# A change to a kernel

A Trainium2 kernel in Tile for eight cores. Each change is traced through the code before it is run; then its result is given, and at the end why.

## The inputs

From the reference program:

~~~python
kernel_name = 'mk_xattn_ffn_d1_seqx_r4_d0751e'
~~~

The reference program's inputs, by name, type and shape, before any split over the cores:

~~~text
x: bfloat16 [16, 256, 256]
ctx_1024: bfloat16 [16, 256, 256]
L0_ffn_gate_w: bfloat16 [8, 256]
L0_ffn_gate_b: bfloat16 [8]
L0_ffn_w1: bfloat16 [8, 1024, 256]
L0_ffn_b1: bfloat16 [8, 1024]
L0_ffn_w2: bfloat16 [8, 256, 1024]
L0_ffn_b2: bfloat16 [8, 256]
~~~

## The kernel

This version passes the check below.

~~~python
import math
import concourse.bass as bass
from concourse import mybir
from concourse.kernels.custom_comms.operand import get_peer_info
from concourse.libnrt import ArmIdentity, PhysicalAddress
bf = mybir.dt.bfloat16
f32 = mybir.dt.float32
f16 = mybir.dt.float16
i32 = mybir.dt.int32
u32 = mybir.dt.uint32
A = mybir.AluOpType
AF = mybir.ActivationFunctionType
AX = mybir.AxisListType
ET = mybir.EngineType
GROUPS = [list(range(8))]
MASK = -1.0e18
EPS = 1e-5
C = 32
ES = 128
XCENG = "VVVV"
RELU = "SSSSSSSS SSSSSSSS SSSSSSSS SSSSSSSS".split()
ORDER = """
LNa:1 LNa:0 LNb:1 LNb:0 LNa:2 LNs:1 XC:0 LNa:3 VT:2 QK:0,1 GCa: QK:0,3 LNs:0 LNb:2 QK:0,2 QKs:0,3 GCb: GCd: LNb:3 QK:0,0
LNs:3 XC:3 QKs:0,2 QK:3,3 QK:3,1 VT:3 QKs:0,0 VT:1 QKs:0,1 QK:3,0 VT:0 QK:3,2 QKs:3,3 LNs:2 MX:0 XC:2 EXp:0 QK:2,0
QKs:3,1 QK:2,1 QK:2,3 EXs:0 QKs:3,2 QKs:3,0 AV:0,2 AV:0,1 WT2p:0 AV:0,3 GCt: WT2p:1 MX:3 WT2s:0 DNa:0 EXp:3 AVs:0,3
AV:0,0 DNb:0 QK:2,2 EXs:3 AVs:0,2 GCc: WT2s:1 DNa:3 AV:3,1 AVs:0,0 AVs:0,1 AV:3,2 WBp: WT1p:1 X1a:0 DNb:3 QKs:2,3 X1b:0
WT1s:1 AV:3,3 R1t:0 QKs:2,1 AV:3,0 R1c:0 BNa:0 QKs:2,2 WBs: BNb:0 R1l:0 XC:1 RS:0 QK:1,0 QKs:2,0 QK:1,2 AVs:3,3 Z:0
R2a:0 MX:2 AVs:3,2 QK:1,3 AVs:3,1 EXp:2 QK:1,1 R2b:0 AVs:3,0 WT1p:0 R2c:0 EXs:2 R2d:0 X1a:3 QKs:1,3 R2e:0 WT1s:0 AV:2,2
AV:2,1 X1b:3 RK:0 QKs:1,1 R2f:0 QKs:1,0 R2g:0 R2h:0 R1t:3 AV:2,3 DP:0 QKs:1,2 BNa:3 DPc:0 AVs:2,3 AV:2,0 MX:1 R1c:3 DS:0
BNb:3 AVs:2,2 R2i:0 DNa:2 RS:3 PTm:0 EXp:1 DNb:2 AVs:2,0 NPC: AVs:2,1 EXs:1 R1l:3 X1a:2 AV:1,1 L1:0,0 PTs:0 R2a:3 L1:0,1
X1b:2 RL:0,0 L1:0,2 R2b:3 AV:1,3 RL:0,1 L1:0,3 Z:3 RL:0,2 L1:0,4 R2c:3 R2d:3 AVs:1,3 R2e:3 RL:0,4 DNa:1 RK:3 RL:0,3
L1:0,5 BNa:2 PTc:0 AVs:1,1 AV:1,2 RL:0,5 L1:0,6 R1t:2 DNb:1 BNb:2 R2f:3 RL:0,6 L1:0,7 R2g:3 AVs:1,2 R1c:2 R2h:3 R2i:3
RL:0,7 AV:1,0 DP:3 PTm:3 AVs:1,0 DPc:3 L2:0,1 X1a:1 PTs:3 X1b:1 DS:3 RS:2 R1l:2 BNa:1 Z:2 YC:0,1 R1t:1 L1:3,0 R2a:2
R1c:1 R2b:2 L1:3,1 R2c:2 R1l:1 R2d:2 PTc:3 RL:3,1 R2e:2 BNb:1 L1:3,2 RS:1 RK:2 L1:3,3 R2f:2 L2:0,0 RL:3,2 R2g:2 R2a:1
Z:1 R2i:2 RL:3,0 R2b:1 R2c:1 RL:3,3 R2h:2 R2d:1 L1:3,4 YC:0,0 DP:2 RL:3,4 L1:3,5 R2e:1 RT:0 DPc:2 RK:1 L1:3,6 R2f:1
RL:3,5 R2g:1 L1:3,7 DS:2 R2i:1 R2h:1 RL:3,6 PTm:1 CB:0 RL:3,7 DP:1 PTs:1 CBv:0 L1:2,0 DPc:1 L1:2,1 GA:0 L2:3,0 DS:1
RL:2,1 PTc:1 RL:2,0 L1:2,2 YC:3,0 L1:2,3 L1:2,4 L2:3,1 RL:2,4 RL:2,3 RL:2,2 PTm:2 L1:2,5 YC:3,1 PTs:2 L1:2,6 RL:2,5 RT:3
L1:2,7 PTc:2 RL:2,6 L1:1,0 RL:2,7 L1:1,1 RL:1,0 L1:1,2 RL:1,1 CB:3 RL:1,2 L1:1,3 CBv:3 L1:1,4 L1:1,5 GA:3 L2:2,0 RL:1,5
RL:1,4 RL:1,3 L1:1,6 YC:2,0 L1:1,7 RL:1,6 L2:2,1 RL:1,7 L2:1,0 YC:2,1 RT:2 L2:1,1 YC:1,0 YC:1,1 CB:2 CBv:2 RT:1 GA:2
CB:1 CBv:1 GA:1
"""
PHYS = {ArmIdentity(k, n=128).logical: k for k in range(128)}
def eight(mask, rank):
    bits = [b for b in range(16) if mask >> b & 1]
    bits = bits[-8:] if rank % 2 else bits[:8]
    return sum(1 << b for b in bits)
def input_shard_spec():
    s = ("core_a", "core_b", "hbm")
    return {"x": (s, None, None), "ctx_1024": (s, None, None)}
def kernel(tc, ins, outs):
    nc = tc.nc
    with (
        tc.sbuf_pool(name="cst", bufs=1) as cst,
        tc.sbuf_pool(name="wk", bufs=4) as wk,
        tc.psum_pool(name="pa", bufs=2) as pa,
        tc.psum_pool(name="pm", bufs=1) as pm,
        tc.psum_pool(name="pf", bufs=3) as pf,
        tc.psum_pool(name="py", bufs=2) as py,
    ):
        rcv = [cst.tile([128, 8, 2, C], bf, name=f"rcv{t}") for t in range(4)]
        yR = [cst.tile([128, 2, 256], bf, name=f"yR{t}") for t in range(4)]
        ev = [cst.tile([128, 8, 256], bf, name=f"ev{t}") for t in range(4)]
        shared = [t[:] for t in rcv + yR + ev]
        with (
            tc.collective(replica_groups=GROUPS, shared_outs=shared, sems=12) as cc,
            tc.manual_schedule(engines={ET.PE, ET.DVE, ET.Activation, ET.Pool, ET.SP}),
        ):
            body(tc, nc, ins, outs, cst, wk, pa, pm, pf, py, cc, rcv, yR, ev)
def body(tc, nc, ins, outs, cst, wk, pa, pm, pf, py, cc, rcv, yR, ev):
    V, G, S, T, Y = nc.vector, nc.gpsimd, nc.scalar, nc.tensor, nc.sync
    x_d = ins["x"].rearrange("a b d -> (a b) d").rearrange("(p j) d -> p j d", p=128)
    c_d = ins["ctx_1024"].rearrange("a b d -> (a b) d").rearrange("(p j) d -> p j d", p=128)
    w1_d, w2_d, b1_d, b2_d = (ins["L0_ffn_" + n] for n in ("w1", "w2", "b1", "b2"))
    gw_d, gb_d = ins["L0_ffn_gate_w"], ins["L0_ffn_gate_b"]
    out_d = outs[0].rearrange("a b d -> (a b) d").rearrange("(r p j) d -> p r j d", r=8, p=128)
    nc.scalar.preload_act_table_set("natural_log_exp_and_others")
    xs = cst.tile([128, 4, 256], bf, name="xs")
    cs = cst.tile([128, 4, 256], bf, name="cs")
    gw_n = cst.tile([8, 256], bf, name="gw_n")
    gb_b = cst.tile([128, 8], bf, name="gb_b")
    Y.dma_start(out=xs[:, 0:2], in_=x_d[:, 0:2])
    S.dma_start(out=cs[:, 0:2], in_=c_d[:, 0:2])
    Y.dma_start(out=gw_n[:], in_=gw_d[:, :])
    Y.dma_start(out=xs[:, 2:4], in_=x_d[:, 2:4])
    S.dma_start(out=cs[:, 2:4], in_=c_d[:, 2:4])
    Y.dma_start(out=gb_b[:], in_=gb_d[:].unsqueeze(0).to_broadcast([128, 8]))
    W1n = cst.tile([128, 8, 256], bf, name="W1n")
    W2n = cst.tile([128, 2, 1024], bf, name="W2n")
    b1n = cst.tile([8, 128], bf, name="b1n")
    b2n = cst.tile([128, 256], bf, name="b2n")
    pid = Y.partition_id()
    Y.dma_start(out=W1n[:], in_=w1_d[bass.ds(pid, 1), :, :].rearrange("a (c p) d -> p (a c) d", p=128))
    Y.dma_start(out=W2n[:], in_=w2_d[bass.ds(pid, 1), :, :].rearrange("a (c p) d -> p (a c) d", p=128))
    Y.dma_start(out=b1n[:], in_=b1_d[bass.ds(pid, 1), :].rearrange("a (c p) -> (a c) p", p=128))
    Y.dma_start(out=b2n[:], in_=b2_d[bass.ds(pid, 1), :].to_broadcast([128, 256]))
    idb = cst.tile([128, 128], bf, name="idb")
    msk = cst.tile([128, 16, 16], bf, name="msk")
    ones_b = cst.tile([128, 128], bf, name="ones_b")
    tri = cst.tile([128, 128], bf, name="tri")
    idh = cst.tile([128, 128], f16, name="idh")
    idf = cst.tile([128, 128], f32, name="idf")
    io8 = cst.tile([128, 8], f32, name="io8")
    ioS = cst.tile([128, 8, C], f16, name="ioS")
    eC = cst.tile([1, 8], bf, name="eC")
    zb = cst.tile([128, 512], bf, name="zb")
    epsc = cst.tile([128, 2], f32, name="epsc")
    pi = cst.tile([128, 2], i32, name="pi")
    pf_ = cst.tile([128, 2], f32, name="pf_")
    npc = cst.tile([128, 1], f32, name="npc")
    gb = cst.tile([128, 8], f32, name="gb")
    V.memset(epsc[:, 0:1], EPS)
    V.memset(epsc[:, 1:2], math.log(0.25))
    V.memset(zb[:], 0.0)
    V.memset(ones_b[:], 1.0)
    V.memset(msk[:], 0.0)
    G.affine_select(out=idb[:], in_=ones_b[:], pattern=[[-1, 128]], compare_op=A.is_equal, fill=0.0,
                    base=0, channel_multiplier=1)
    G.affine_select(out=msk[:], in_=msk[:], pattern=[[1, 16], [-1, 16]], compare_op=A.is_ge, fill=MASK,
                    base=0, channel_multiplier=0)
    G.affine_select(out=tri[:], in_=ones_b[:], pattern=[[1, 128]], compare_op=A.is_ge, fill=0.0,
                    base=0, channel_multiplier=-1)
    G.iota(io8[:], [[1, 8]], base=0, channel_multiplier=0, allow_small_or_imprecise_dtypes=True)
    G.iota(eC[:], [[ES, 8]], base=0, channel_multiplier=0, allow_small_or_imprecise_dtypes=True)
    G.iota(pi[:, 0:1], [[1, 1]], base=0, channel_multiplier=1)
    G.iota(ioS[:], [[ES, 8], [1, C]], base=1, channel_multiplier=0, allow_small_or_imprecise_dtypes=True)
    V.tensor_copy(out=idf[:], in_=idb[:])
    V.tensor_copy(out=idh[:], in_=idb[:])
    small = pm.tile([128, 512], f32, name="small")
    def warm(n):
        w = pf.tile([128, 512], f32, tag="f", name="warm")
        for _ in range(n):
            T.matmul(w[:], idb[:], zb[:], start=True, stop=True)
    gT = cst.tile([128, 2, 8], f32, name="gT")
    gwf = cst.tile([8, 256], f32, name="gwf")
    gsum = cst.tile([8, 2], f32, name="gsum")
    gwc = cst.tile([8, 256], f32, name="gwc")
    def GCa():
        S.activation(out=gwf[:], in_=gw_n[:], func=AF.Identity, accum_out=gsum[:, 0:1])
    def GCb():
        S.mul(gsum[:, 1:2], gsum[:, 0:1], -1.0 / 256)
    def GCd():
        S.activation(out=gwc[:], in_=gwf[:], func=AF.Identity, bias=gsum[:, 1:2])
    def GCt():
        for dc in range(2):
            T.transpose(small[:, 480 + dc * 8:488 + dc * 8], gwc[:, dc * 128:dc * 128 + 128], idf[0:8, 0:8])
    def GCc():
        S.copy(out=gT[:].rearrange("p a b -> p (a b)"), in_=small[:, 480:496])
    def NPC():
        V.tensor_scalar(out=pi[:, 1:2], in0=pi[:, 0:1], scalar1=4, scalar2=None, op0=A.arith_shift_right)
        V.tensor_copy(out=pf_[:], in_=pi[:])
        V.tensor_scalar(out=npc[:], in0=pf_[:, 1:2], scalar1=float(16 - ES), scalar2=pf_[:, 0:1], op0=A.mult, op1=A.subtract)
        V.tensor_scalar(out=npc[:], in0=npc[:], scalar1=-1.0, scalar2=None, op0=A.add)
    vt = cst.tile([128, 4, 16, 16], bf, name="vt")
    xc = cst.tile([128, 4, 256], bf, name="xc")
    QB = [(4 * b, 4 * b + 4, 4 * b + 4) for b in range(4)]
    XCE = [{"V": V, "G": G}[c] for c in XCENG]
    class H:
        pass
    st = [H() for _ in range(4)]
    def new(t, name, shape, dt):
        a = wk.tile(shape, dt, tag=name, name=name)
        setattr(st[t], name, a)
        return a
    def LNa(t):
        V.bn_stats(out=new(t, "bs", [128, 6], f32)[:], in_=xs[:, t, :])
    def LNb(t):
        V.bn_aggr(out=new(t, "mv", [128, 2], f32)[:], in_=st[t].bs[:])
    def XC(t):
        XCE[t].tensor_scalar(out=xc[:, t], in0=xs[:, t], scalar1=st[t].mv[:, 0:1], scalar2=None, op0=A.subtract)
    def LNs(t):
        lv = new(t, "lv", [128, 1], f32)
        rq = new(t, "rq", [128, 1], f32)
        S.activation(out=lv[:], in_=st[t].mv[:, 1:2], func=AF.Ln, bias=epsc[:, 0:1])
        S.activation(out=rq[:], in_=lv[:], func=AF.Exp, scale=-0.5, bias=epsc[:, 1:2])
    def VT(t):
        S.copy(out=vt[:, t].rearrange("p d k -> p k d"), in_=cs[:, t, :].rearrange("p (k d) -> p k d", d=16))
    def QK(t, b):
        q0, q1, nk = QB[b]
        p = new(t, f"pq{b}", [128, 4, nk, 16], bf)
        qv = xc[:, t, :].rearrange("p (q d) -> p q d", d=16)
        kv = cs[:, t, :].rearrange("p (k d) -> p k d", d=16)
        (G if b == 1 else V).tensor_tensor(
            out=p[:], in0=qv[:, q0:q1, :].unsqueeze(2).to_broadcast([128, 4, nk, 16]),
            in1=kv[:, 0:nk, :].unsqueeze(1).to_broadcast([128, 4, nk, 16]), op=A.mult)
    def QKs(t, b):
        q0, q1, nk = QB[b]
        if b == 3:
            st[t].sp = pa.tile([128, 512], f32, tag="a", name="sp")[:, 0:256]
            T.matmul(st[t].sp, idb[:], msk[:].rearrange("p q k -> p (q k)"), start=True, stop=True)
        sv = st[t].sp.rearrange("p (q k) -> p q k", k=16)
        for d in range(16):
            T.matmul(sv[:, q0:q1, 0:nk], idb[:], getattr(st[t], f"pq{b}")[:, :, :, d], start=False, stop=d == 15, skip_group_check=True)
    def MX(t):
        ngm = new(t, "ngm", [128, 16], bf)
        V.tensor_reduce(out=ngm[:], in_=st[t].sp.rearrange("p (q k) -> p q k", k=16), axis=AX.X, op=A.max, negate=True)
    def EXp(t):
        T.matmul(st[t].sp.rearrange("p (q k) -> p q k", k=16), idb[:], st[t].ngm[:].unsqueeze(2).to_broadcast([128, 16, 16]),
                 start=False, stop=True, skip_group_check=True)
    def EXs(t):
        E = new(t, "E", [128, 16, 16], bf)
        S.activation(out=E[:].rearrange("p q k -> p (q k)"), in_=st[t].sp, func=AF.Exp, scale=st[t].rq[:])
    def DNa(t):
        V.tensor_reduce(out=new(t, "dn", [128, 16], f32)[:], in_=st[t].E[:], axis=AX.X, op=A.add)
    def DNb(t):
        V.reciprocal(out=new(t, "ri", [128, 16], f32)[:], in_=st[t].dn[:])
    def AV(t, b):
        q0, q1, nk = QB[b]
        p = new(t, f"pv{b}", [128, 4, 16, nk], bf)
        (G if b == 1 else V).tensor_tensor(
            out=p[:], in0=st[t].E[:, q0:q1, 0:nk].unsqueeze(2).to_broadcast([128, 4, 16, nk]),
            in1=vt[:, t, :, 0:nk].unsqueeze(1).to_broadcast([128, 4, 16, nk]), op=A.mult)
    def AVs(t, b):
        q0, q1, nk = QB[b]
        if b == 3:
            st[t].op = pa.tile([128, 512], f32, tag="a", name="op")[:, 0:256]
        ov = st[t].op.rearrange("p (q d) -> p q d", d=16)
        for k in range(nk):
            T.matmul(ov[:, q0:q1, :], idb[:], getattr(st[t], f"pv{b}")[:, :, :, k], start=b == 3 and k == 0, stop=k == nk - 1,
                     skip_group_check=True)
    x1 = [cst.tile([128, 256], f32, name=f"x1_{t}") for t in range(4)]
    def X1a(t):
        on = new(t, "on", [128, 256], f32)
        V.tensor_tensor(out=on[:].rearrange("p (q d) -> p q d", d=16), in0=st[t].op.rearrange("p (q d) -> p q d", d=16),
                        in1=st[t].ri[:].unsqueeze(2).to_broadcast([128, 16, 16]), op=A.mult)
    def X1b(t):
        V.tensor_tensor(out=x1[t][:], in0=st[t].on[:], in1=xs[:, t], op=A.add)
    def R1t(t):
        st[t].xt = pf.tile([128, 512], f32, tag="f", name="xt")
        for dc in range(2):
            T.transpose(st[t].xt[:, dc * 128:dc * 128 + 128], x1[t][:, dc * 128:dc * 128 + 128], idf[:])
    def R1c(t):
        x1T = new(t, "x1T", [128, 2, 128], f32)
        S.copy(out=x1T[:].rearrange("p a b -> p (a b)"), in_=st[t].xt[:, 0:256])
    def R1l(t):
        for dc in range(2):
            T.matmul(small[:, 64 + 8 * t:72 + 8 * t], st[t].x1T[:, dc, :], gT[:, dc, :], start=dc == 0, stop=dc == 1)
    def BNa(t):
        V.bn_stats(out=new(t, "bs2", [128, 6], f32)[:], in_=x1[t][:])
    def BNb(t):
        V.bn_aggr(out=new(t, "mv2", [128, 2], f32)[:], in_=st[t].bs2[:])
    def RS(t):
        lv = new(t, "lv2", [128, 1], f32)
        r = new(t, "r2", [128, 1], f32)
        S.activation(out=lv[:], in_=st[t].mv2[:, 1:2], func=AF.Ln, bias=epsc[:, 0:1])
        S.activation(out=r[:], in_=lv[:], func=AF.Exp, scale=-0.5)
    def R2a(t):
        V.scalar_tensor_tensor(out=new(t, "l1", [128, 8], f32)[:], in0=small[:, 64 + 8 * t:72 + 8 * t], scalar=st[t].r2[:], in1=gb[:],
                               op0=A.mult, op1=A.add)
    def R2b(t):
        V.max(out=new(t, "mx", [128, 8], f32)[:], in_=st[t].l1[:])
    def R2c(t):
        V.max_index(out=new(t, "ix", [128, 8], u32)[:], in_max=st[t].mx[:], in_values=st[t].l1[:])
    def R2d(t):
        V.tensor_copy(out=new(t, "ixf", [128, 1], f32)[:], in_=st[t].ix[:, 0:1])
    def R2e(t):
        V.tensor_scalar(out=new(t, "oh", [128, 8], bf)[:], in0=io8[:], scalar1=st[t].ixf[:], scalar2=None, op0=A.is_equal)
    def RK(t):
        rk = small[:, 96 + 8 * t:104 + 8 * t]
        T.matmul(rk, ones_b[0:1, :], eC[:], start=True, stop=True)
        T.matmul(rk, tri[:], st[t].oh[:], start=False, stop=True, skip_group_check=True)
    def R2f(t):
        V.tensor_tensor(out=new(t, "jr", [128, 8], f32)[:], in0=small[:, 96 + 8 * t:104 + 8 * t], in1=st[t].oh[:], op=A.mult)
    def R2g(t):
        V.tensor_reduce(out=new(t, "sl", [128, 1], f32)[:], in_=st[t].jr[:], axis=AX.X, op=A.add)
    def R2h(t):
        V.tensor_scalar(out=new(t, "pmx", [128, 8 * C], bf)[:], in0=ioS[:].rearrange("p e c -> p (e c)"), scalar1=st[t].sl[:],
                        scalar2=None, op0=A.is_equal)
    def R2i(t):
        V.tensor_copy(out=new(t, "s16", [128, 1], f16)[:], in_=st[t].sl[:])
    def Z(t):
        z = new(t, "z", [128, 256], bf)
        G.tensor_scalar(out=z[:], in0=x1[t][:], scalar1=st[t].mv2[:, 0:1], scalar2=st[t].r2[:], op0=A.subtract, op1=A.mult)
    def DP(t):
        st[t].xp = pf.tile([128, 512], f32, tag="f", name="xp")
        for dc in range(2):
            T.matmul(st[t].xp[:, dc * 256:dc * 256 + 256], st[t].z[:, dc * 128:dc * 128 + 128], st[t].pmx[:], start=True, stop=True)
    def DPc(t):
        snd = new(t, "snd", [128, 8, 2, C], bf)
        S.copy(out=snd[:].rearrange("p e a c -> p a e c"), in_=st[t].xp[:].rearrange("p (a e c) -> p a e c", a=2, c=C))
    def DS(t):
        inc = cc.remote_dma_broadcast_einops(rcv[t][:].rearrange("p r a c -> p r (a c)"), st[t].snd[:].rearrange("p s a c -> p s (a c)"),
                                             remote_sem=cc.sems[t], rearrange="R p S f -> S p R f")
        cc.wait_inc(cc.sems[t], inc, acquire=[rcv[t][:]])
    PT = [cst.tile([128, 2, 128], bf, name=f"PT{t}") for t in range(4)]
    def PTm(t):
        st[t].sr = pf.tile([128, 512], f32, tag="f", name="sr")
        T.matmul(st[t].sr[:, 0:128], st[t].s16[:].to_broadcast([128, 128]), idh[:], start=True, stop=True)
    def PTs(t):
        S.activation(out=new(t, "srw", [128, 128], f16)[:], in_=st[t].sr[:, 0:128], func=AF.Identity, bias=npc[:, 0:1])
    def PTc(t):
        for b in range(2):
            G.tensor_scalar(out=PT[t][:, b, :], in0=st[t].srw[:], scalar1=16.0 * b, scalar2=None, op0=A.is_equal)
    w1T = cst.tile([128, 2, 1024], bf, name="w1T")
    w2T = cst.tile([128, 8, 256], bf, name="w2T")
    b1T = cst.tile([128, 8], f32, name="b1T")
    pws = {}
    def WT1p(dc):
        pw = pws["1", dc] = pf.tile([128, 8, 128], bf, tag="f", name="pw")
        for hc in range(8):
            T.transpose(pw[:, hc, :], W1n[:, hc, dc * 128:dc * 128 + 128], idb[:])
    def WT1s(dc):
        S.copy(out=w1T[:, dc, :], in_=pws["1", dc][:].rearrange("p a b -> p (a b)"))
    def WT2p(q):
        pw = pws["2", q] = pf.tile([128, 4, 2, 128], bf, tag="f", name="pw2")
        for hc in range(4):
            for dc in range(2):
                T.transpose(pw[:, hc, dc, :], W2n[:, dc, (4 * q + hc) * 128:(4 * q + hc) * 128 + 128], idb[:])
    def WT2s(q):
        S.copy(out=w2T[:, 4 * q:4 * q + 4, :].rearrange("p a b -> p (a b)"), in_=pws["2", q][:].rearrange("p a b c -> p (a b c)"))
    def WBp():
        pws["b"] = pf.tile([128, 1024], bf, tag="f", name="pb")
        T.transpose(pws["b"][:, 0:8], b1n[:], idb[0:8, 0:8])
    def WBs():
        S.copy(out=b1T[:], in_=pws["b"][:, 0:8])
    def L1(t, hc):
        hp = st[t].__dict__.setdefault("hp", {})
        hp[hc] = pf.tile([128, 512], f32, tag="f", name="hp")[:, 0:256]
        for dc in range(2):
            mv = rcv[t][:, :, dc, :].rearrange("p r (b c) -> p b r c", c=16)
            T.matmul(hp[hc], w1T[:, dc, hc * 128:hc * 128 + 128], mv, start=dc == 0, stop=dc == 1)
    def RL(t, hc):
        if not hasattr(st[t], "hT"):
            new(t, "hT", [128, 8, 256], bf)
        hT, hp = st[t].hT, st[t].hp[hc]
        if RELU[t][hc] == "S":
            S.activation(out=hT[:, hc, :], in_=hp, func=AF.Relu, bias=b1T[:, hc:hc + 1])
        else:
            V.tensor_scalar(out=hT[:, hc, :], in0=hp, scalar1=b1T[:, hc:hc + 1], scalar2=0.0, op0=A.add, op1=A.max)
    def L2(t, b):
        yp = st[t].__dict__.setdefault("yp", {})
        yp[b] = py.tile([128, 512], f32, tag="y", name="yp")[:, 0:256]
        for hc in range(8):
            T.matmul(yp[b], st[t].hT[:, hc, b * 128:b * 128 + 128], w2T[:, hc, :], start=hc == 0, stop=hc == 7)
    def YC(t, b):
        if not hasattr(st[t], "yS"):
            new(t, "yS", [128, 2, 256], bf)
        V.tensor_tensor(out=st[t].yS[:, b, :], in0=st[t].yp[b], in1=b2n[:], op=A.add)
    def RT(t):
        sem = cc.sems[4 + t]
        inc = cc.remote_dma_broadcast_einops(yR[t][:], st[t].yS[:], remote_sem=sem, rearrange="R (S c) b f -> S (R c) b f")
        cc.wait_inc(sem, inc, acquire=[yR[t][:]])
    def CB(t):
        fp = st[t].fp = py.tile([128, 512], f32, tag="y", name="fp")[:, 0:256]
        for b in range(2):
            T.matmul(fp, PT[t][:, b, :], yR[t][:, b, :], start=b == 0, stop=b == 1)
    def CBv(t):
        V.tensor_tensor(out=new(t, "mine", [128, 256], bf)[:], in0=st[t].fp, in1=x1[t][:], op=A.add)
    def GA(t):
        sem = cc.sems[8 + t]
        for arm in tc.SwitchCoreId([ET.Pool], n=128):
            rank = arm.logical % 8
            dst = PhysicalAddress.from_phys(PHYS[arm.logical - rank])
            info = get_peer_info(arm.pa, dst)
            cc.remote_dma(ev[t][:, rank, :], st[t].mine[:], remote_sem=sem, pid=info.peer_pid,
                          routing_id=info.peer_routing_id, dma_engine_mask=eight(info.peer_dma_mask, rank))
            if rank == 0:
                cc.wait_inc(sem, 64, acquire=[ev[t][:]])
        with tc.If(pid == 0):
            Y.dma_start(out=out_d[:, :, t, :], in_=ev[t][:])
    fns = dict(locals())
    warm(7)
    G.tensor_copy(out=gb[:], in_=gb_b[:])
    for name in ORDER.split():
        fn, args = name.split(":")
        fns[fn](*map(int, filter(None, args.split(","))))
~~~

## The check

Each version is built for the chip and then run in the instruction-level simulator with its race detector on. The run must end, and the outputs must be finite and agree with the reference within bounds. A version can fail by a data race, a semaphore race, a deadlock, NaN or inf, wrong values, a read of memory that it has not written, or a refusal by the build. The simulator fills memory that was never written with NaN and refuses most reads of bytes that still belong to an earlier tile. Tile gives a tile its slot at its first write; tiles of one tag take their slots in the order in which the code first writes them, while other ready work may be reordered; a deadlock over slots is found when the kernel is built.

## Change 1, to the kernel above

~~~diff
--- before.py
+++ after.py
@@ -20,24 +20,24 @@
 XCENG = "VVVV"
 RELU = "SSSSSSSS SSSSSSSS SSSSSSSS SSSSSSSS".split()
 ORDER = """
-LNa:1 LNa:0 LNb:1 LNb:0 LNa:2 LNs:1 XC:0 LNa:3 VT:2 QK:0,1 GCa: QK:0,3 LNs:0 LNb:2 QK:0,2 QKs:0,3 GCb: GCd: LNb:3 QK:0,0
-LNs:3 XC:3 QKs:0,2 QK:3,3 QK:3,1 VT:3 QKs:0,0 VT:1 QKs:0,1 QK:3,0 VT:0 QK:3,2 QKs:3,3 LNs:2 MX:0 XC:2 EXp:0 QK:2,0
-QKs:3,1 QK:2,1 QK:2,3 EXs:0 QKs:3,2 QKs:3,0 AV:0,2 AV:0,1 WT2p:0 AV:0,3 GCt: WT2p:1 MX:3 WT2s:0 DNa:0 EXp:3 AVs:0,3
-AV:0,0 DNb:0 QK:2,2 EXs:3 AVs:0,2 GCc: WT2s:1 DNa:3 AV:3,1 AVs:0,0 AVs:0,1 AV:3,2 WBp: WT1p:1 X1a:0 DNb:3 QKs:2,3 X1b:0
-WT1s:1 AV:3,3 R1t:0 QKs:2,1 AV:3,0 R1c:0 BNa:0 QKs:2,2 WBs: BNb:0 R1l:0 XC:1 RS:0 QK:1,0 QKs:2,0 QK:1,2 AVs:3,3 Z:0
-R2a:0 MX:2 AVs:3,2 QK:1,3 AVs:3,1 EXp:2 QK:1,1 R2b:0 AVs:3,0 WT1p:0 R2c:0 EXs:2 R2d:0 X1a:3 QKs:1,3 R2e:0 WT1s:0 AV:2,2
-AV:2,1 X1b:3 RK:0 QKs:1,1 R2f:0 QKs:1,0 R2g:0 R2h:0 R1t:3 AV:2,3 DP:0 QKs:1,2 BNa:3 DPc:0 AVs:2,3 AV:2,0 MX:1 R1c:3 DS:0
-BNb:3 AVs:2,2 R2i:0 DNa:2 RS:3 PTm:0 EXp:1 DNb:2 AVs:2,0 NPC: AVs:2,1 EXs:1 R1l:3 X1a:2 AV:1,1 L1:0,0 PTs:0 R2a:3 L1:0,1
-X1b:2 RL:0,0 L1:0,2 R2b:3 AV:1,3 RL:0,1 L1:0,3 Z:3 RL:0,2 L1:0,4 R2c:3 R2d:3 AVs:1,3 R2e:3 RL:0,4 DNa:1 RK:3 RL:0,3
-L1:0,5 BNa:2 PTc:0 AVs:1,1 AV:1,2 RL:0,5 L1:0,6 R1t:2 DNb:1 BNb:2 R2f:3 RL:0,6 L1:0,7 R2g:3 AVs:1,2 R1c:2 R2h:3 R2i:3
-RL:0,7 AV:1,0 DP:3 PTm:3 AVs:1,0 DPc:3 L2:0,1 X1a:1 PTs:3 X1b:1 DS:3 RS:2 R1l:2 BNa:1 Z:2 YC:0,1 R1t:1 L1:3,0 R2a:2
-R1c:1 R2b:2 L1:3,1 R2c:2 R1l:1 R2d:2 PTc:3 RL:3,1 R2e:2 BNb:1 L1:3,2 RS:1 RK:2 L1:3,3 R2f:2 L2:0,0 RL:3,2 R2g:2 R2a:1
-Z:1 R2i:2 RL:3,0 R2b:1 R2c:1 RL:3,3 R2h:2 R2d:1 L1:3,4 YC:0,0 DP:2 RL:3,4 L1:3,5 R2e:1 RT:0 DPc:2 RK:1 L1:3,6 R2f:1
-RL:3,5 R2g:1 L1:3,7 DS:2 R2i:1 R2h:1 RL:3,6 PTm:1 CB:0 RL:3,7 DP:1 PTs:1 CBv:0 L1:2,0 DPc:1 L1:2,1 GA:0 L2:3,0 DS:1
-RL:2,1 PTc:1 RL:2,0 L1:2,2 YC:3,0 L1:2,3 L1:2,4 L2:3,1 RL:2,4 RL:2,3 RL:2,2 PTm:2 L1:2,5 YC:3,1 PTs:2 L1:2,6 RL:2,5 RT:3
-L1:2,7 PTc:2 RL:2,6 L1:1,0 RL:2,7 L1:1,1 RL:1,0 L1:1,2 RL:1,1 CB:3 RL:1,2 L1:1,3 CBv:3 L1:1,4 L1:1,5 GA:3 L2:2,0 RL:1,5
-RL:1,4 RL:1,3 L1:1,6 YC:2,0 L1:1,7 RL:1,6 L2:2,1 RL:1,7 L2:1,0 YC:2,1 RT:2 L2:1,1 YC:1,0 YC:1,1 CB:2 CBv:2 RT:1 GA:2
-CB:1 CBv:1 GA:1
+PZ:0 PZ:2 PZ:3 PZ:1 LNa:1 LNa:0 LNb:1 LNb:0 XC:1 XC:0 GCa: QK:0,3 QK:0,1 VT:3 GCb: QK:0,0 GCd: QKs:0,3 QK:0,2 LNs:0
+QK:1,1 LNa:2 GCt: QKs:0,2 VT:2 QK:1,3 GCc: VT:1 QKs:0,1 QK:1,2 LNs:1 QKs:1,3 LNb:2 VT:0 MX:0 LNs:2 QK:1,0 EXp:0 XC:2
+QKs:1,2 QK:2,3 EXs:0 QKs:1,1 AV:0,1 AV:0,0 WT1p:0 AV:0,2 WT2p:1 AV:0,3 WT1s:0 QK:2,1 DNa:0 AVs:0,3 QK:2,0 WT2s:1 MX:1
+AVs:0,2 QK:2,2 AVs:0,0 AVs:0,1 DNb:0 LNa:3 WBp: EXp:1 X1a:0 WT2p:0 WBs: EXs:1 LNb:3 X1b:0 WT1p:1 AV:1,1 XC:3 BNa:0 R1t:0
+QK:3,2 QKs:2,3 R1c:0 BNb:0 AV:1,3 QK:3,1 R1l:0 RS:0 QKs:2,1 AV:1,2 WT1s:1 R2a:0 AVs:1,3 Z:0 QK:3,0 AV:1,0 LNs:3 R2b:0
+AVs:1,2 DNa:1 WT2s:0 R2c:0 AVs:1,1 DNb:1 R2d:0 AVs:1,0 R2e:0 QKs:2,2 X1a:1 RK:0 R2f:0 X1b:1 R2g:0 MX:2 R1t:1 R2h:0 R2i:0
+R1c:1 QK:3,3 DP:0 PTm:0 R1l:1 DPc:0 BNa:1 EXp:2 QKs:3,3 BNb:1 NPC: EXs:2 DS:0 RS:1 QKs:3,2 AV:2,1 AV:2,2 PTs:0 QKs:3,1
+R2a:1 AV:2,0 R2b:1 L1:0,0 R2c:1 MX:3 Z:1 L1:0,1 RL:0,0 R2d:1 AV:2,3 L1:0,2 RL:0,1 EXp:3 L1:0,3 RL:0,2 R2e:1 DNa:2 L1:0,4
+PTc:0 EXs:3 RK:1 AVs:2,3 RL:0,4 R2f:1 R2g:1 L1:0,5 R2h:1 AV:3,1 AVs:2,2 AV:3,3 RL:0,5 DP:1 RL:0,3 AV:3,2 AVs:2,1 DPc:1
+L1:0,6 DNb:2 DNa:3 AVs:2,0 L1:0,7 RL:0,6 AVs:3,3 DS:1 DNb:3 R2i:1 X1a:2 RL:0,7 AV:3,0 PTm:1 AVs:3,1 X1b:2 PTs:1 AVs:3,2
+BNa:2 PTc:1 AVs:3,0 R1t:2 X1a:3 L1:1,0 R1c:2 L1:1,1 X1b:3 RL:1,0 R1l:2 BNb:2 BNa:3 RS:2 R1t:3 BNb:3 L1:1,2 RS:3 L2:0,0
+R2a:2 Z:2 R2b:2 R1c:3 R2c:2 RL:1,2 R2d:2 R2e:2 RL:1,1 L1:1,3 Z:3 YC:0,0 RK:2 R1l:3 RL:1,3 R2f:2 R2g:2 L1:1,4 R2h:2
+L1:1,5 R2a:3 RL:1,4 DP:2 R2b:3 RL:1,5 R2c:3 R2i:2 L1:1,6 R2d:3 R2e:3 L1:1,7 RL:1,6 RK:3 L2:0,1 DPc:2 R2f:3 FBa: R2g:3
+RL:1,7 R2h:3 DS:2 R2i:3 PTm:2 DP:3 YC:0,1 PTs:2 FBb: L2:1,1 DPc:3 FBc: RT:0 PTc:2 L1:2,0 YC:1,1 PTm:3 L1:2,1 DS:3 PTs:3
+FB: RL:2,1 PTc:3 L1:2,2 RL:2,0 CB:0 RL:2,2 L1:2,3 CBv:0 L1:2,4 L2:1,0 GA:0 RL:2,4 RL:2,3 L1:2,5 YC:1,0 L1:2,6 RL:2,5
+L1:2,7 RT:1 RL:2,6 L1:3,0 RL:2,7 L1:3,1 RL:3,0 L1:3,2 RL:3,1 CB:1 RL:3,2 L1:3,3 CBv:1 L1:3,4 L1:3,5 GA:1 L2:2,0 RL:3,5
+RL:3,4 RL:3,3 L1:3,6 YC:2,0 L1:3,7 RL:3,6 L2:2,1 RL:3,7 L2:3,1 YC:2,1 RT:2 L2:3,0 YC:3,1 YC:3,0 CB:2 CBv:2 RT:3 GA:2
+CB:3 CBv:3 GA:3
 """
 PHYS = {ArmIdentity(k, n=128).logical: k for k in range(128)}
 def eight(mask, rank):
@@ -107,6 +107,10 @@
     pi = cst.tile([128, 2], i32, name="pi")
     pf_ = cst.tile([128, 2], f32, name="pf_")
     npc = cst.tile([128, 1], f32, name="npc")
+    thr = cst.tile([128, 8], f32, name="thr")
+    jra = cst.tile([128, 4, 8], f32, name="jra")
+    ovo = cst.tile([128, 4, 8], bf, name="ovo")
+    fbi = cst.tile([1, 1], i32, name="fbi")
     gb = cst.tile([128, 8], f32, name="gb")
     V.memset(epsc[:, 0:1], EPS)
     V.memset(epsc[:, 1:2], math.log(0.25))
@@ -121,6 +125,7 @@
                     base=0, channel_multiplier=-1)
     G.iota(io8[:], [[1, 8]], base=0, channel_multiplier=0, allow_small_or_imprecise_dtypes=True)
     G.iota(eC[:], [[ES, 8]], base=0, channel_multiplier=0, allow_small_or_imprecise_dtypes=True)
+    G.iota(thr[:], [[ES, 8]], base=C, channel_multiplier=0, allow_small_or_imprecise_dtypes=True)
     G.iota(pi[:, 0:1], [[1, 1]], base=0, channel_multiplier=1)
     G.iota(ioS[:], [[ES, 8], [1, C]], base=1, channel_multiplier=0, allow_small_or_imprecise_dtypes=True)
     V.tensor_copy(out=idf[:], in_=idb[:])
@@ -174,22 +179,33 @@
         S.activation(out=rq[:], in_=lv[:], func=AF.Exp, scale=-0.5, bias=epsc[:, 1:2])
     def VT(t):
         S.copy(out=vt[:, t].rearrange("p d k -> p k d"), in_=cs[:, t, :].rearrange("p (k d) -> p k d", d=16))
+    pq01 = [cst.tile([128, 8, 8, 16], bf, name=f"pq01_{t}") for t in range(4)]
+    def PZ(t):
+        V.memset(pq01[t][:, 0:4, 4:8, :], 0.0)
     def QK(t, b):
         q0, q1, nk = QB[b]
-        p = new(t, f"pq{b}", [128, 4, nk, 16], bf)
+        p = new(t, f"pq{b}", [128, 4, nk, 16], bf)[:] if b > 1 else pq01[t][:, q0:q1, 0:nk, :]
         qv = xc[:, t, :].rearrange("p (q d) -> p q d", d=16)
         kv = cs[:, t, :].rearrange("p (k d) -> p k d", d=16)
         (G if b == 1 else V).tensor_tensor(
-            out=p[:], in0=qv[:, q0:q1, :].unsqueeze(2).to_broadcast([128, 4, nk, 16]),
+            out=p, in0=qv[:, q0:q1, :].unsqueeze(2).to_broadcast([128, 4, nk, 16]),
             in1=kv[:, 0:nk, :].unsqueeze(1).to_broadcast([128, 4, nk, 16]), op=A.mult)
+    def pqt(t, b):
+        return pq01[t] if b == 1 else getattr(st[t], f"pq{b}")
+    def PQ(t, b):
+        n = {1: [128, 8, 8, 8], 2: [128, 4, 12, 8], 3: [128, 4, 16, 8]}[b]
+        p = pqt(t, b)
+        V.tensor_tensor(out=new(t, f"pr{b}", n, bf)[:], in0=p[:, :, :, 0:8], in1=p[:, :, :, 8:16], op=A.add)
     def QKs(t, b):
-        q0, q1, nk = QB[b]
+        q0, q1, nk = QB[b] if b > 1 else (0, 8, 8)
         if b == 3:
             st[t].sp = pa.tile([128, 512], f32, tag="a", name="sp")[:, 0:256]
             T.matmul(st[t].sp, idb[:], msk[:].rearrange("p q k -> p (q k)"), start=True, stop=True)
         sv = st[t].sp.rearrange("p (q k) -> p q k", k=16)
-        for d in range(16):
-            T.matmul(sv[:, q0:q1, 0:nk], idb[:], getattr(st[t], f"pq{b}")[:, :, :, d], start=False, stop=d == 15, skip_group_check=True)
+        half = hasattr(st[t], f"pr{b}")
+        src, n = (getattr(st[t], f"pr{b}"), 8) if half else (pqt(t, b), 16)
+        for d in range(n):
+            T.matmul(sv[:, q0:q1, 0:nk], idb[:], src[:, :, :, d], start=False, stop=d == n - 1, skip_group_check=True)
     def MX(t):
         ngm = new(t, "ngm", [128, 16], bf)
         V.tensor_reduce(out=ngm[:], in_=st[t].sp.rearrange("p (q k) -> p q k", k=16), axis=AX.X, op=A.max, negate=True)
@@ -209,13 +225,19 @@
         (G if b == 1 else V).tensor_tensor(
             out=p[:], in0=st[t].E[:, q0:q1, 0:nk].unsqueeze(2).to_broadcast([128, 4, 16, nk]),
             in1=vt[:, t, :, 0:nk].unsqueeze(1).to_broadcast([128, 4, 16, nk]), op=A.mult)
+    def PV(t, b):
+        q0, q1, nk = QB[b]
+        p = getattr(st[t], f"pv{b}")
+        V.tensor_tensor(out=new(t, f"ps{b}", [128, 4, 16, nk // 2], bf)[:], in0=p[:, :, :, 0:nk // 2], in1=p[:, :, :, nk // 2:nk], op=A.add)
     def AVs(t, b):
         q0, q1, nk = QB[b]
+        half = hasattr(st[t], f"ps{b}")
+        src, nk = (getattr(st[t], f"ps{b}"), nk // 2) if half else (getattr(st[t], f"pv{b}"), nk)
         if b == 3:
             st[t].op = pa.tile([128, 512], f32, tag="a", name="op")[:, 0:256]
         ov = st[t].op.rearrange("p (q d) -> p q d", d=16)
         for k in range(nk):
-            T.matmul(ov[:, q0:q1, :], idb[:], getattr(st[t], f"pv{b}")[:, :, :, k], start=b == 3 and k == 0, stop=k == nk - 1,
+            T.matmul(ov[:, q0:q1, :], idb[:], src[:, :, :, k], start=b == 3 and k == 0, stop=k == nk - 1,
                      skip_group_check=True)
     x1 = [cst.tile([128, 256], f32, name=f"x1_{t}") for t in range(4)]
     def X1a(t):
@@ -259,9 +281,9 @@
         T.matmul(rk, ones_b[0:1, :], eC[:], start=True, stop=True)
         T.matmul(rk, tri[:], st[t].oh[:], start=False, stop=True, skip_group_check=True)
     def R2f(t):
-        V.tensor_tensor(out=new(t, "jr", [128, 8], f32)[:], in0=small[:, 96 + 8 * t:104 + 8 * t], in1=st[t].oh[:], op=A.mult)
+        V.tensor_tensor(out=jra[:, t, :], in0=small[:, 96 + 8 * t:104 + 8 * t], in1=st[t].oh[:], op=A.mult)
     def R2g(t):
-        V.tensor_reduce(out=new(t, "sl", [128, 1], f32)[:], in_=st[t].jr[:], axis=AX.X, op=A.add)
+        V.tensor_reduce(out=new(t, "sl", [128, 1], f32)[:], in_=jra[:, t, :], axis=AX.X, op=A.add)
     def R2h(t):
         V.tensor_scalar(out=new(t, "pmx", [128, 8 * C], bf)[:], in0=ioS[:].rearrange("p e c -> p (e c)"), scalar1=st[t].sl[:],
                         scalar2=None, op0=A.is_equal)
@@ -290,6 +312,60 @@
     def PTc(t):
         for b in range(2):
             G.tensor_scalar(out=PT[t][:, b, :], in0=st[t].srw[:], scalar1=16.0 * b, scalar2=None, op0=A.is_equal)
+    def FBa():
+        V.tensor_tensor(out=ovo[:], in0=jra[:], in1=thr[:].unsqueeze(1).to_broadcast([128, 4, 8]), op=A.is_gt)
+    def FBb():
+        T.matmul(small[0:1, 128:160], ones_b[:, 0:1], ovo[:].rearrange("p t e -> p (t e)"), start=True, stop=True)
+    def FBc():
+        with nc.allow_low_precision(reason="a count up to 512"):
+            V.tensor_reduce(out=fbi[:], in_=small[0:1, 128:160], axis=AX.X, op=A.add)
+    def FB():
+        n = nc.values_load(fbi[0:1, 0:1], engines=(ET.PE, ET.Activation, ET.DVE, ET.SP), min_val=0, max_val=512)
+        with tc.If(n > 0):
+            zT = cst.tile([128, 2, 512], bf, name="fzT")
+            uT = cst.tile([128, 2, 1024], bf, name="fuT")
+            vT = cst.tile([128, 8, 256], bf, name="fvT")
+            hT = cst.tile([128, 8, 512], bf, name="fhT")
+            cT = cst.tile([128, 8], f32, name="fcT")
+            for dc in range(2):
+                p = pf.tile([128, 1024], bf, tag="f", name="fz")
+                for t in range(4):
+                    T.transpose(p[:, t * 128:t * 128 + 128], st[t].z[:, dc * 128:dc * 128 + 128], idb[:])
+                S.copy(out=zT[:, dc, :], in_=p[:, 0:512])
+            for e in range(8):
+                Y.dma_start(out=W1n[:], in_=w1_d[e].rearrange("(c p) d -> p c d", p=128))
+                Y.dma_start(out=W2n[:], in_=w2_d[e].rearrange("(c p) d -> p c d", p=128))
+                Y.dma_start(out=b1n[:], in_=b1_d[e].rearrange("(c p) -> c p", p=128))
+                b2e = wk.tile([128, 256], bf, tag="b2e", name="b2e")
+                Y.dma_start(out=b2e[:], in_=b2_d[e:e + 1, :].to_broadcast([128, 256]))
+                p = pf.tile([128, 1024], bf, tag="f", name="fb")
+                T.transpose(p[:, 0:8], b1n[:], idb[0:8, 0:8])
+                S.copy(out=cT[:], in_=p[:, 0:8])
+                for dc in range(2):
+                    p = pf.tile([128, 8, 128], bf, tag="f", name="fw")
+                    for hc in range(8):
+                        T.transpose(p[:, hc, :], W1n[:, hc, dc * 128:dc * 128 + 128], idb[:])
+                    S.copy(out=uT[:, dc, :], in_=p[:].rearrange("p a b -> p (a b)"))
+                for q in range(2):
+                    p = pf.tile([128, 4, 2, 128], bf, tag="f", name="fw")
+                    for hc in range(4):
+                        for dc in range(2):
+                            T.transpose(p[:, hc, dc, :], W2n[:, dc, (4 * q + hc) * 128:(4 * q + hc) * 128 + 128], idb[:])
+                    S.copy(out=vT[:, 4 * q:4 * q + 4, :].rearrange("p a b -> p (a b)"), in_=p[:].rearrange("p a b c -> p (a b c)"))
+                for hc in range(8):
+                    p = pf.tile([128, 512], f32, tag="f", name="fh")
+                    for dc in range(2):
+                        T.matmul(p[:], uT[:, dc, hc * 128:hc * 128 + 128], zT[:, dc, :], start=dc == 0, stop=dc == 1)
+                    S.activation(out=hT[:, hc, :], in_=p[:], func=AF.Relu, bias=cT[:, hc:hc + 1])
+                for t in range(4):
+                    p = pf.tile([128, 512], f32, tag="f", name="fy")
+                    for hc in range(8):
+                        T.matmul(p[:, 0:256], hT[:, hc, t * 128:t * 128 + 128], vT[:, hc, :], start=hc == 0, stop=hc == 7)
+                    y = wk.tile([128, 256], f32, tag="fyb", name="fyb")
+                    V.tensor_tensor(out=y[:], in0=p[:, 0:256], in1=b2e[:], op=A.add)
+                    of = wk.tile([128, 1], f32, tag="fof", name="fof")
+                    V.tensor_copy(out=of[:], in_=ovo[:, t, e:e + 1])
+                    V.scalar_tensor_tensor(out=x1[t][:], in0=y[:], scalar=of[:], in1=x1[t][:], op0=A.mult, op1=A.add)
     w1T = cst.tile([128, 2, 1024], bf, name="w1T")
     w2T = cst.tile([128, 8, 256], bf, name="w2T")
     b1T = cst.tile([128, 8], f32, name="b1T")
~~~

### Trace

1. Hunks in diff order.
   - `ORDER` is rewritten: tile 1 is the second tile, `PZ`, `FBa`, `FBb`, `FBc` and `FB` appear, and `QKs:t,0` disappears.
   - New `cst` tiles are `thr`, `jra`, `ovo`, `fbi`; `thr` gets an iota on Pool.
   - `pq01` replaces wk tags `pq0`/`pq1`; `QKs(t,1)` covers queries 0-7, keys 0-7.
   - `PQ` and `PV` are defined, with `half` branches in `QKs` and `AVs`.
   - `R2f`/`R2g` go through `jra` instead of tag `jr`.
   - `FBa/FBb/FBc/FB` count overflow, branch on it and recompute; they touch `small[0:1,128:160]`, tag `f`, `W1n/W2n/b1n` and `x1`.

2. Is any byte of `pq01` read before it is written? `QK(t,0)` writes `[0:4, 0:4]`, `QK(t,1)` writes `[4:8, 0:8]`, and `PZ(t)` zeroes `[0:4, 4:8]`; together they fill the [8,8] block. `QKs(t,1)` reads `src[:, :, :, d]` for d = 0..15. By tile:
   - t=0: `QK:0,1`, `QK:0,0`, then `QKs:0,1`.
   - t=1: `QK:1,1`, `QK:1,0`, then `QKs:1,1`.
   - t=2: `QK:2,1`, `QK:2,0`, then `QKs:2,1`.
   - t=3: `QK:3,1`, `QK:3,0`, then `QKs:3,1`.
   
   All four `PZ` stand first. The zero block adds 0 to scores already at MASK, so values hold.

3. Score group: `QKs(t,3)` opens `sp` with the mask matmul and `start=True`; it is first for every t. The others use `start=False` over columns whose bits are set. `pr` and `ps` are never made, since `ORDER` has no `PQ` or `PV`, so n = 16 and nk is unchanged.

4. Tag `a`, two slots. Order of first writes: sp0, sp1, op0 (after `EXs:0`), sp2 (after `EXs:1`), op1 (after `X1a:0`), sp3 (after `X1a:1`), op2 (after `EXs:2`), op3 (after `EXs:3`). Each release precedes its claimant in the code; no cycle.

5. Producers before consumers in the new order.
   - `XC:1`, `XC:0`, `XC:2`, `XC:3` precede their `QK`s. `LNs:t` precedes `EXs:t`, and each `VT:t` precedes that tile's `AV`s.
   - `GCa GCb GCd GCt GCc` stay in sequence before `R1l:0`; `NPC` precedes `PTs:0`.
   - `X1a:3` follows `AVs:3,0` and `DNb:3`. `R1l:3` follows `R1c:3`, and `R2a:3` follows `RS:3`.
   - `DP:3` follows `Z:3` and `R2h:3`; `PTm:3` follows `R2i:3`.
   - `L1:0,0` follows `WT1s:0`, `WT1s:1`, `WBs` and `DS:0`; `L2:0,0` follows `RL:0,7`, `WT2s:0` and `WT2s:1`.

6. Tag `f`, three slots.
   - Early: warm, `WT1p:0`, `WT2p:1`; two stores free slots; then `WBp`, `WT2p:0`, `WBs`, `WT1p:1`, `R1t:0`: at most three live.
   - Middle: at `DP:1` only hp(0,3) is live beside it. At `L1:1,2` the live ones are hp(1,1), xt3 and itself; `R1c:3` follows. At `L1:1,7` they are xp2, hp(1,6) and itself; `RL:1,6` follows.
   - At `FB`, `PTs:3` and `DPc:3` are done, but hp(2,0) and hp(2,1) await `RL` after the branch. One slot remains. Can the body run in one? Each `p` there is evacuated by `S.copy`, `S.activation` or `V.tensor_tensor` before the next `p` is written, so it needs one at a time.
   - Late: hp(3,3), (3,4), (3,5) fill three, then three `RL`s drain them.

7. Tag `y`, two slots: yp(0,0), yp(0,1), yp(1,1) are each drained by `YC` before the next claimant. fp0 precedes yp(1,0), with `CBv:0` between. yp(2,1) and yp(3,1) fill both, and `YC:2,1` precedes `L2:3,0`. No cycle.

8. Does `FBb`'s `start=True` damage another group in `small`? The Trainium skill's PSUM page says it clears bits, not data, over the bank in the written quadrants. The `R1l` and `RK` groups each issue two consecutive PE matmuls, and that skill's TensorE page says matmuls complete in program order. `FBb` falls between none of them; the rk and logit data remain, and their last readers precede it anyway. Columns 128:160 lie outside 64:128 and 480:496. Tile serializes accesses to one bank from two engines.

9. Overflow arithmetic. rk is 128e plus an inclusive rank, so a token in slot r has `jra` = 128e + r at its expert and 0 elsewhere. `thr` = 128e + 32, so `is_gt` is true only for r > 32; zeros never pass. `ioS` covers ranks 1..32, so exactly the undispatched tokens are flagged. The largest value, 896 + 128 = 1024, is below 1153 and exact in fp16. `FBa` stands after `R2f:3`, so all four rows of `jra` exist.

10. `FBb`: lhsT `[128,1]`, rhs `[128,32]`, out `[1,32]` fp32. `FBc` reduces one PSUM input on DVE into int32 in SBUF, inside `allow_low_precision`; a count up to 512 is exact. `fbi` is written before `values_load`.

11. Is Pool's absence from `engines=(ET.PE, ET.Activation, ET.DVE, ET.SP)` a fault? The body issues only `T`, `S`, `V` and `Y`, exactly those four. No collective send or wait is inside, so a core taking the branch alone strands no peer. Tile schedules the If as a unit and generates its semaphores; the count is local.

12. Body legality.
   - `zT` reads `st[t].z` for four tiles; tag `z` has four slots, and every `Z` precedes.
   - Outputs are [128,1024] bf16 or [128,512] fp32, each one 2 KiB bank. Transposes are bf16 to bf16.
   - `W1n`, `W2n`, `b1n` are overwritten only after `WT1p`, `WT2p`, `WBp`; `w1T` and `w2T` stay intact for later `L1`/`L2`.
   - `b2e`, `fyb`, `fof` rotate over four slots, released by DVE reads. `of` is fp32 `[128,1]`, and `x1` is updated in place at equal offsets.
   - Could `x1` be modified too early? `BNa`, `R1t` and `Z` for all tiles precede `FB`; `CBv` follows it. An overflow token has an all-zero `PT` column, so its FFN term comes from here once.

13. Space: growth is about 8 KiB for `pq01` less 6 KiB removed, plus some 18 KiB of `f*` tiles and about 6 KiB of wk: under 30 KiB. The large earlier tiles come to roughly 155 KiB, so the total stays clear of the 208 KiB usable.

14. Collectives: `DS`, `RT`, `GA` each keep their own semaphore `t`, `4+t`, `8+t`. Every core runs the same order, and each send precedes its wait. `RT:0` before `DS:3` is the same on all cores, so no cross-core cycle forms.

15. No fault was found. The riskiest new access is the `QKs(t,1)` read of the rectangle nobody multiplies into, closed by `V.memset(pq01[t][:, 0:4, 4:8, :], 0.0)`. Next is `FB` with two hp tiles live, closed by the one free slot. The residual risk is the builder's treatment of a four-engine `tc.If` under manual schedule, which the printed lines do not contradict. The forecast is a pass.

Verdict before the run: it passes the check (chance of passing: 80 in 100).

### Result

The version deadlocked.

~~~text
concourse.bass_interp.DeadlockException: Deadlock detected!
Tile fz_1104 (needed by I-1098, BassTileConditionalBlock from kernel.py::324) is waiting for a slot of tag 'f' of pool 'pf' (bufs=3); only 2 of that tag's slots are held (by hp_1071, hp_1078), but this control-flow block can't start until as many are free as its body uses.
If the tiles on a line above must be live at the same time, raise bufs= for their tag or give some of them another tag.
Core 0, ins I-2205, InstActivation from kernel.py::402 deadlocked waiting for instruction I-1098, BassTileConditionalBlock from kernel.py::324 to start in instruction I-2205
Core 0, ins I-2209, InstMatmult from kernel.py::396 deadlocked waiting for instruction I-1098, BassTileConditionalBlock from kernel.py::324 to start in instruction I-2209
Core 0, ins I-2209, InstMatmult from kernel.py::396 deadlocked waiting for instruction I-2191, InstMatmult from kernel.py::363 to start in instruction I-2209
Core 0, ins I-2210, InstMatmult from kernel.py::396 deadlocked waiting for instruction I-2209, InstMatmult from kernel.py::396 to start in instruction I-2210
Core 0, ins I-2210, InstMatmult from kernel.py::396 deadlocked waiting for instruction I-2191, InstMatmult from kernel.py::363 to start in instruction I-2210
Core 0, ins I-2211, InstActivation from kernel.py::402 deadlocked waiting for instruction I-2205, InstActivation from kernel.py::402 to start in instruction I-2211
Core 0, ins I-2213, InstMatmult from kernel.py::421 deadlocked waiting for instruction I-2210, InstMatmult from kernel.py::396 to start in instruction I-2213
Core 0, ins I-2214, InstMatmult from kernel.py::421 deadlocked waiting for instruction I-2213, InstMatmult from kernel.py::421 to start in instruction I-2214
Core 0, ins I-2215, InstActivation from kernel.py::402 deadlocked waiting for instruction I-2210, InstMatmult from kernel.py::396 to complete in instruction I-2215
[cut]
~~~

## Trying a fix

The message says that `fz_1104`, needed by block I-1098 at line 324 (`tc.If` in `FB`), waits for tag 'f': `hp_1071` and `hp_1078` hold two of three slots, and the block starts only when as many are free as its body uses. The new `ORDER` places `L1:2,0` and `L1:2,1` before `FB:`, but `RL:2,1` and `RL:2,0` after it. Those reads (likely I-2205 and a later one, line 402) wait for the block, while the block waits for the slots they release. The body rotates several `f` tiles, so its demand exceeds the one free slot that step 6 accepted. The message is cut. A repair must empty `f` before the block. `DPc:3` and `PTs:3` already precede it; moving both `RL`s suffices, without more PSUM. The body's other tags are its own.

~~~diff
--- before.py
+++ after.py
@@ -35,5 +35,5 @@
 L1:1,5 R2a:3 RL:1,4 DP:2 R2b:3 RL:1,5 R2c:3 R2i:2 L1:1,6 R2d:3 R2e:3 L1:1,7 RL:1,6 RK:3 L2:0,1 DPc:2 R2f:3 FBa: R2g:3
 RL:1,7 R2h:3 DS:2 R2i:3 PTm:2 DP:3 YC:0,1 PTs:2 FBb: L2:1,1 DPc:3 FBc: RT:0 PTc:2 L1:2,0 YC:1,1 PTm:3 L1:2,1 DS:3 PTs:3
-FB: RL:2,1 PTc:3 L1:2,2 RL:2,0 CB:0 RL:2,2 L1:2,3 CBv:0 L1:2,4 L2:1,0 GA:0 RL:2,4 RL:2,3 L1:2,5 YC:1,0 L1:2,6 RL:2,5
+RL:2,1 RL:2,0 FB: PTc:3 L1:2,2 CB:0 RL:2,2 L1:2,3 CBv:0 L1:2,4 L2:1,0 GA:0 RL:2,4 RL:2,3 L1:2,5 YC:1,0 L1:2,6 RL:2,5
 L1:2,7 RT:1 RL:2,6 L1:3,0 RL:2,7 L1:3,1 RL:3,0 L1:3,2 RL:3,1 CB:1 RL:3,2 L1:3,3 CBv:1 L1:3,4 L1:3,5 GA:1 L2:2,0 RL:3,5
 RL:3,4 RL:3,3 L1:3,6 YC:2,0 L1:3,7 RL:3,6 L2:2,1 RL:3,7 L2:3,1 YC:2,1 RT:2 L2:3,0 YC:3,1 YC:3,0 CB:2 CBv:2 RT:3 GA:2
~~~

Both `hp` tiles now have their last reader before the block, and `xp` and `sr` of tile 3 are drained too, so all three `f` slots can become free. `hT` merely gets its first write earlier, within four slots. SBUF totals roughly 171 KiB, below 208. The remaining risk is a second fault inside the four-engine block, whose body the deadlock kept from being scheduled, or a block demand counted above three. Both look less likely than a pass. Chance of passing: 82 in 100.

The patched version passed the check.

The run confirms that the cycle is gone, and no second fault showed behind it; it was not run on a chip. The patch cures the fault for the check. It gives up leaving the `RL:2,1` and `RL:2,0` reads until after the block. "A repair must empty `f`" is too strong: the demand is unprinted, and a body using fewer slots would do. Another place is to move `L1:2,0` and `L1:2,1` behind `FB:`.

## Why change 1 failed

The deciding rule is the message's: a control-flow block "can't start until as many are free as its body uses". The body's demand is not printed; it allocates 2 + 8 × 17 = 138 `f` tiles through `p = pf.tile(...)`, so likely all three slots are wanted. Before the change no `tc.If` body allocated a tile: the one in `GA` holds only a DMA, so `hp` tiles could be live anywhere.

On a chip. The build stops while the instructions are being ordered, so no program exists and nothing reaches a chip.

The trace in hindsight. Step 6 went wrong. It counted rightly ("hp(2,0) and hp(2,1) await `RL` after the branch. One slot remains"), then asked "Can the body run in one?" and closed it because each `p` is evacuated before the next is written. That assumed slots are granted to the block's tiles one by one, as outside it. Step 11 had written "Tile schedules the If as a unit" but used it only for semaphores. Taken with `ORDER`, it shows that no `RL` outside can interleave, so whatever the body needs must be free at entry. The message supplies the slot rule, without a number; the pass of the patched version, which changes only the place of the two `RL`s, bears it out.

Step 15 called this the second riskiest access and closed it with "the one free slot", the very number that was too small. Step 14's "each send precedes its wait" treats `cc.wait_inc` as an executed wait; by default it holds no engine, though its conclusion is unaffected. Step 13's "roughly 155 KiB" is too high: the tiles printed before the change add up to about 145 KiB a partition. Its conclusion stands, and no space fault was reported.

To carry over. When a change puts a `tc.If` whose body allocates tiles of a shared pool tag into a hand-made order, list the tiles of that tag live at the block's place and whether their last reads come after it. Compare the free slots with what the body uses as a whole, not with what one tile at a time would need.
